# A change to a kernel

A Trainium2 kernel in raw Bass. Each change is traced through the code before it is run; then its result is given, and at the end why.

## The inputs

The reference program's inputs, by name, type and shape:

~~~text
x: float32 [2, 512, 128]
ctx_768: float32 [2, 154, 96]
mask_1x1xSxS2_bk0: bool [1, 1, 512, 154]
L0_xattn_ln_gamma: float32 [128]
L0_xattn_ln_beta: float32 [128]
L0_xattn_Wq: float32 [128, 1024]
L0_xattn_Wkv: float32 [96, 2048]
L0_xattn_Wo: float32 [1024, 128]
L0_xattn_bo: float32 [128]
L0_ffn_gate_w: float32 [8, 128]
L0_ffn_up_w: float32 [8, 128, 128]
L0_ffn_up_b: float32 [8, 128]
L0_ffn_down_w: float32 [8, 128, 128]
L0_ffn_down_b: float32 [8, 128]
L0_ffn_sh_up_w: float32 [128, 128]
L0_ffn_sh_up_b: float32 [128]
L0_ffn_sh_down_w: float32 [128, 128]
L0_ffn_sh_down_b: float32 [128]
L1_xattn_Wq: float32 [128, 512]
L1_xattn_Wk: float32 [96, 512]
L1_xattn_Wv: float32 [96, 512]
L1_xattn_Wo: float32 [512, 128]
L1_xattn_bo: float32 [128]
L1_ffn_Wq: float32 [128, 128]
L1_ffn_Wk: float32 [128, 128]
L1_ffn_Wv: float32 [128, 128]
L1_ffn_Wo: float32 [128, 128]
L1_ffn_g1: float32 [128]
L1_ffn_b1: float32 [128]
L1_ffn_g2: float32 [128]
L1_ffn_b2: float32 [128]
L1_ffn_Wg: float32 [128, 8]
L1_ffn_W1: float32 [8, 128, 64]
L1_ffn_W2: float32 [8, 64, 128]
~~~

## The kernel

This version passes the check below. Parts that the changes do not touch are left out, as marked.

~~~python
import struct
from contextlib import ExitStack
import concourse.bass as bass
from concourse import mybir
F32 = mybir.dt.float32
BF16 = mybir.dt.bfloat16
U32 = mybir.dt.uint32
ALU = mybir.AluOpType
ACT = mybir.ActivationFunctionType
AX = mybir.AxisListType
P = 128
EPS = 1e-5
# ... lines 13 to 15 left out
def build(nc, t, out):
    B, S, D = t["x"].shape
    _, T, C = t["ctx_768"].shape
    QT = S // P
# ... lines 20 to 25 left out
    E = t["L0_ffn_up_w"].shape[0]
# ... lines 27 to 38 left out
    with ctx:
        def sb(name, shape, dt=F32):
            return ctx.enter_context(nc.sbuf_tensor(name, shape, dt))
        def sem(name):
            return ctx.enter_context(nc.semaphore(name))
# ... lines 44 to 59 left out
        OT = late[:, 0:2 * S].rearrange("p (c s) -> p c s", s=S)
        xh = sb("xh", [P, B, QT, D])
        xT = sb("xT", [P, B, S])
        ident = sb("ident", [P, P])
        identb = sb("identb", [P, P], BF16)
        rows = sb("rows", [16, P])
        cols = sb("cols", [P, 16])
# ... lines 67 to 69 left out
        mv = sb("mv", [P, B, QT, 2])
        ve = sb("ve", [P, B, QT])
        rstd = sb("rstd", [P, B, QT])
# ... lines 73 to 85 left out
        xa = []
# ... lines 87 to 117 left out
        def hidden(n, b):
            if n == 0:
                return R1[:, (E + 1) * b:(E + 1) * (b + 1), :]
            return xa[1].space[:, E // 2 * S * b:E // 2 * S * (b + 1)].rearrange("p (c s) -> p c s", s=S)
# ... lines 122 to 129 left out
        gwr = sb("gwr", [E, D])
        gateT = sb("gateT", [P, E])
        dnb = sb("dnb", [E, D])
        Wg = sb("Wg", [P, E])
        W1 = sb("W1", [P, E, EH])
        W2 = sb("W2", [P, E // 2, D])
        lg = sb("lg", [P, B, QT, E])
        ex = sb("ex", [P, B, QT, E])
        g1 = sb("g1", [P, B, QT, 4])
        top = sb("top", [P, B, QT, 8])
        topi = sb("topi", [P, B, QT, 8], U32)
        topf = sb("topf", [P, B, QT, 8])
        iota = sb("iota", [P, E])
        iotai = sb("iotai", [P, E], mybir.dt.int32)
        oh = sb("oh", [P, B, QT, 2, E])
        comb = sb("comb", [P, B, QT, E])
        combT = xa[0].Wv[0:E, :].rearrange("p (b s) -> p b s", b=B)
        cr = sb("cr", [P, B, QT, E])
# ... lines 148 to 153 stand in the diff
        qkr = m.take(2 * S).rearrange("p (i s) -> p i s", i=2)
        stackq = [m.take(HS // 2 * S // 2, BF16).rearrange("p (c s) -> p c s", s=S) for _ in range(B)]
        stackk = [m.take(HS // 2 * S // 2, BF16).rearrange("p (c s) -> p c s", s=S) for _ in range(B)]
        TERMS = 6 * DS
        wide_v = QT * HS * STRIP
        m.used = xa[0].words - B * wide_v
        VS = [m.take(wide_v) for _ in range(B)]
# ... lines 161 to 168 left out
        pS = [ctx.enter_context(nc.psum_tensor(f"pS{i}", [P, 1024], F32)) for i in range(2)]
        pT = [ctx.enter_context(nc.psum_tensor(f"pT{i}", [P, 512], F32)) for i in range(2)]
        pC = [ctx.enter_context(nc.psum_tensor(f"pC{i}", [P, 512], F32)) for i in range(2)]
        BANK = {f"{r}{i}": b[i] for r, b in (("S", pS), ("T", pT), ("C", pC)) for i in range(2)}
        FULL = {n: sem(f"{n}_full") for n in BANK}
        FREE = {n: sem(f"{n}_free") for n in BANK}
        RING = {"S": ("S0", "S1"), "T": ("T0", "T1"), "C": ("C0", "C1"), "W": ("T0", "T1", "C1"), "A": ("C0",),
                "K": ("T0", "T1", "C0", "C1")}
        uses = {r: 0 for r in RING}
        turns = {n: 0 for n in BANK}
        at = {}
        W = {k: sem(f"ld_{k}") for k in ("x0", "x1", "ctx", "rows", "mask", "Wq0", "Wk0", "Wv0", "Wo0", "bo", "gate",
                                         "upw", "dnw", "Wq1", "Wk1", "Wv1", "Wo1", "Wg", "Ws", "W1", "W2")}
        ident_ready = sem("ident_ready")
        consts = sem("consts")
        ctx_ready = sem("ctx_ready")
        vt_pads = sem("vt_pads")
        exp_ready = sem("exp_ready")
        v_used = sem("v_used")
        p_ready = sem("p_ready")
        nm_ready = sem("nm_ready")
        stats_ready = sem("stats_ready")
        rstd_ready = sem("rstd_ready")
        xh_ready = sem("xh_ready")
        xb_ready = sem("xb_ready")
        mask_ready = sem("mask_ready")
        allow_ready = sem("allow_ready")
        mp_ready = sem("mp_ready")
        lg_ready = sem("lg_ready")
        ex_ready = sem("ex_ready")
        rounded = [sem("q_rounded"), sem("k_rounded")]
        thirds = [sem("q_thirds"), sem("k_thirds")]
        cparts_ready = sem("cparts_ready")
        kpads_ready = sem("kpads_ready")
        wqk_ready = sem("wqk_ready")
        vpads_ready = sem("vpads_ready")
        parked = [sem("q_parked"), sem("k_parked")]
        stacked = [sem("stacked_first"), sem("stacked_others")]
# ... lines 207 to 212 stand in the diff
        block = ctx.enter_context(nc.Block())
        units = [(b, g) for b in range(B) for g in range(HS // G4)]
        PARKS = (3, 4)
        STACK_LOADS = 4
        def filled(eng, key):
            bank, turn = at[key]
            eng.wait_ge(FULL[bank], turn + 1)
            return BANK[bank]
        def freed(key):
            return FREE[at[key][0]]
        def taken(eng, key):
            eng.wait_ge(freed(key), at[key][1] + 1)
# ... lines 225 to 229 left out
        def _(pe):
            mm = nc.tensor.matmul
            tr = nc.tensor.transpose
            def claim(ring, key):
                bank = RING[ring][uses[ring] % len(RING[ring])]
                assert key not in at, key
                at[key] = (bank, turns[bank])
                if turns[bank]:
                    pe.wait_ge(FREE[bank], turns[bank])
                uses[ring] += 1
                turns[bank] += 1
                return BANK[bank]
            def warm(ring, count):
                bank = RING[ring][uses[ring] % len(RING[ring])]
                if turns[bank]:
                    pe.wait_ge(FREE[bank], turns[bank])
                for _ in range(count):
                    mm(BANK[bank][:, 0:S].rearrange("p (q k) -> p q k", q=QT), identb[:, :],
                       identb[:, :].unsqueeze(1).broadcast_to([P, QT, P]), start=True, stop=True)
            def full(key):
                return FULL[at[key][0]]
            def xt(stage, b, ring="C"):
                pe.wait_ge(xh_ready, stage * B + b + 1)
# ... lines 253 to 255 left out
                last.then_inc(full(("xT", stage, b)), 1)
            def context():
                pe.wait_ge(ident_ready, 1)
                warm("K", 6)
                pe.wait_ge(W["ctx"], 32)
# ... lines 261 to 264 left out
                last.then_inc(full("ctxT"), 1)
            def columns():
                pe.wait_ge(W["rows"], 16 * 8)
                ps = claim("K", "cols")
                tr(ps[:, 0:15], rows[0:15, :], ident[0:15, 0:15]).then_inc(full("cols"), 1)
                pe.wait_ge(W["gate"], 16)
                ps = claim("K", "gateT")
                tr(ps[:, 0:E], gwr[:, :], ident[0:E, 0:E]).then_inc(full("gateT"), 1)
            def context_rows(a, what, cs, ring):
                n, w = a.n, {"k": a.Wk, "v": a.Wv}[what]
                if cs[0] == 0:
                    pe.wait_ge(W[f"W{what}{n}"], 16)
                    taken(pe, "ctxT")
                for c in cs:
                    ps = claim(ring, (what + "T", n, c))
                    mm(ps[:, 0:B * T].rearrange("p (b k) -> p b k", b=B), w[0:C, c * P:(c + 1) * P],
                       ctxT[:, :, :], start=True, stop=True).then_inc(full((what + "T", n, c)), 1)
            def folded_values(a, b, g):
                n = a.n
                if (b, g) == (0, 0):
                    pe.wait_ge(W[f"Wo{n}"], 16)
# ... lines 286 to 294 left out
                last.then_inc(full(("vo", n, b, g)), 1)
            def query(a, b, c, ring="T"):
                n = a.n
                if b == 0 and c == 0:
                    pe.wait_ge(W[f"Wq{n}"], 16)
# ... lines 300 to 302 left out
                mm(ps[:, :], a.Wq[:, c * P:(c + 1) * P], xT[:, b, :],
                   start=True, stop=True).then_inc(full(("q", n, b, c)), 1)
            def scores(a, t):
# ... lines 306 to 318 left out
                last.then_inc(full(("s", n, t)), 1)
            def turn(a, t):
# ... lines 321 to 325 left out
                last.then_inc(full(("pt", n, t)), 1)
            def turn_rests(a, row):
# ... lines 328 to 332 left out
                last.then_inc(full(("pr", n, row)), 1)
# ... lines 334 to 346 left out
            def values_rests(a, row):
# ... lines 348 to 354 left out
                last.then_inc(full(("o", n, row)), 1)
# ... lines 356 to 426 left out
            def gate(n, b, ring="C"):
                taken(pe, ("xT", 1 + 3 * n, b))
                if n == 0:
                    taken(pe, "gateT")
                else:
                    pe.wait_ge(W["Wg"], 16)
                ps = claim(ring, ("gate", n, b))
                for q in range(QT):
                    last = mm(ps[:, q * E:(q + 1) * E], xT[:, b, q * P:(q + 1) * P],
                              gateT[:, :] if n == 0 else Wg[:, :], start=True, stop=True)
                last.then_inc(full(("gate", n, b)), 1)
            def up0(b, k):
                if k == 0:
                    pe.wait_ge(W["upw"], 32)
# ... lines 441 to 443 left out
                last.then_inc(full(("up", 0, b, k)), 1)
            def up1(b, e):
                if e == 0:
                    pe.wait_ge(W["W1"], 16)
# ... lines 448 to 451 left out
                last.then_inc(full(("up", 1, b, e)), 1)
            def weight_rows(n, b, ring="C"):
# ... lines 454 to 458 left out
                last.then_inc(full(("cT", n, b)), 1)
                if n == 0:
# ... lines 461 to 463 left out
                    last.then_inc(full(("combT", b)), 1)
            def weights(n, b, e):
                taken(pe, ("cT", n, b))
                if (n, b, e) == (0, 0, 0):
                    pe.wait_ge(consts, 1)
                if n == 0:
                    ps = claim("T", ("cb", n, b, e))
                    last = mm(ps[:, :], selc[:, e, :], cT[:, b, :], start=True, stop=True)
                else:
                    ps = claim("S", ("cb", n, b, e))
                    for i in range(4):
                        last = mm(ps[EH * (i % 2):EH * (i % 2 + 1), S * (i // 2):S * (i // 2 + 1)],
                                  selc[:, 4 * e + i, 0:EH], cT[:, b, :], start=True, stop=True)
                last.then_inc(full(("cb", n, b, e)), 1)
            def downs(n, b, e, qs=range(QT)):
                first, last_e = (-2, E - 1) if n == 0 else (0, E // 2 - 1)
                if e == first and qs[0] == 0:
                    claim("S", ("dn", n, b))
                    pe.wait_ge(W["dnw"] if n == 0 else W["W2"], 48 if n == 0 else 16)
                ps = BANK[at[("dn", n, b)][0]]
                if e == -2:
                    taken(pe, ("combT", b))
                elif e == -1:
                    taken(pe, ("up", n, b, E // 2))
                elif n == 0:
                    taken(pe, ("cb", n, b, e))
                else:
                    taken(pe, ("cb", n, b, e // 2))
                for q in qs:
                    t_ = slice(q * P, (q + 1) * P)
                    if e == -2:
                        h, w = combT[:, b, t_], dnb[:, :]
                    else:
                        k = e % (E + 1) if n == 0 else e
                        h, w = hidden(n, b)[:, k, t_], dnw[:, k, :] if n == 0 else W2[:, k, :]
                    last = mm(ps[:, q * D:(q + 1) * D], h, w, start=(e == first and q == 0),
                              stop=(e == last_e), skip_group_check=True)
                if e == last_e and qs[-1] == QT - 1:
                    last.then_inc(full(("dn", n, b)), 1)
            def ffn0():
# ... lines 504 to 514 left out
                gate(0, 1)
# ... lines 516 to 518 left out
                weights(0, 0, 0)
                weights(0, 0, 1)
                for b in range(B):
                    downs(0, b, -2)
                    downs(0, b, -1)
                    for e in range(E):
                        downs(0, b, e)
                        if b == 0 and e == 3:
                            weight_rows(0, 1)
                        if e + 2 < E:
                            weights(0, b, e + 2)
                        elif b == 0:
                            weights(0, 1, e + 2 - E)
                        if b == 1 and e == 2:
                            xt(2, 0)
                        if b == 1 and e == 4:
                            query(xa[1], 0, 0, "C")
                            query(xa[1], 0, 1, "C")
                        if b == 1 and e == 5:
                            scores(xa[1], 0)
                            query(xa[1], 0, 2, "C")
                            query(xa[1], 0, 3, "C")
            def ffn1_first(u, kt):
# ... lines 542 to 547 stand in the diff
                    up1(0, 0)
                if (u, kt) == (0, 3):
                    up1(0, 1)
                if (u, kt) == (1, 1):
                    weight_rows(1, 0, "W")
                if u == 1 and kt >= 2:
# ... lines 554 to 573 stand in the diff
                pe.wait_ge(W["Ws"], 64)
                pe.wait_ge(wqk_ready, 2)
                taken(pe, ("xT", 3, b))
                ps = claim("S", ("qk", b))
                for i in range(2):
                    last = mm(ps[:, S * i:S * (i + 1)], Wqk[:, i, :], xT[:, b, :], start=True, stop=True)
                last.then_inc(full(("qk", b)), 1)
            def self_vs(b):
                ps = claim("T", ("vs", b))
                for q in range(QT):
                    last = mm(ps[:, q * D:(q + 1) * D], xT[:, b, q * P:(q + 1) * P], Ws[:, 2, :],
                              start=True, stop=True)
                last.then_inc(full(("vs", b)), 1)
            def self_attention():
                uu, G = units, HS // G4
                pairs = iter([(u, k) for u in range(len(uu)) for k in range(8)])
                def score_pair():
# ... lines 591 to 597 left out
                    ps = claim("S", ("ss", u, k))
# ... lines 599 to 602 left out
                    last.then_inc(full(("ss", u, k)), 1)
                def values(u, kt, pv):
# ... lines 605 to 609 left out
                    last.then_inc(full(("spv", u)) if kt == QT - 1 else p_used, 1)
                def maxima(u):
# ... lines 612 to 616 left out
                    last.then_inc(full(("smT", u)), 1)
                def back(u):
# ... lines 619 to 622 left out
                    last.then_inc(full(("sO", u)), 1)
                def row_outT(b):
# ... lines 625 to 628 left out
                    last.then_inc(full(("onT", b)), 1)
                def row_project(b):
# ... lines 631 to 635 left out
                    last.then_inc(full(("sproj", b)), 1)
# ... lines 637 to 649 left out
                for u in range(len(uu)):
# ... lines 651 to 654 left out
                    for kt in range(QT):
                        for j in range(G4):
                            c, r = (G4 * g + j) // 2, slice(64 * (j % 2), 64 * (j % 2) + TERMS + 2)
                            ps = claim("W", ("sst", u, kt, j))
                            mm(ps[:, :], stackk[b][r, c, kt * P:(kt + 1) * P], stackq[b][r, c, :],
                               start=True, stop=True).then_inc(full(("sst", u, kt, j)), 1)
# ... lines 661 to 666 left out
                            if j == 2 and kt == 1:
                                pv = claim("A", ("spv", u))
# ... lines 669 to 677 left out
                        if u < len(uu) - 1:
                            ffn1_first(u, kt)
                        else:
                            downs(1, 0, kt, (2, 3))
                    values(u, QT - 1, pv)
                back(len(uu) - 1)
                warm("W", 4)
# ... lines 685 to 691 stand in the diff
            columns()
            xt(0, 0, "K")
            context_rows(xa[0], "k", range(2, 4), "K")
            cross0()
            ffn0()
            cross1()
# ... lines 698 to 700 left out
        def _(act):
            A = nc.scalar
            cp = A.copy
            def xt(stage, b):
                ps = filled(act, ("xT", stage, b))
                if stage in (0, 3, 4):
                    c = {0: 0, 3: 2, 4: 4}[stage]
                    if (stage, b) == (0, 0):
                        taken(act, "cols")
                    A.activation(xT[:, b, :], ps[:, :], ACT.Identity, bias=cols[:, c + 1:c + 2],
                                 scale=cols[:, c:c + 1]).then_inc(freed(("xT", stage, b)), 1)
                else:
                    cp(xT[:, b, :], ps[:, :]).then_inc(freed(("xT", stage, b)), 1)
            def context_rows(a, what, cs):
                for c in cs:
                    ps = filled(act, (what + "T", a.n, c))
                    if what == "k":
                        last = cp(a.KT[:, c, :, :].rearrange("p b k -> p (b k)"), ps[:, 0:B * T])
# ... lines 719 to 723 left out
                    last.then_inc(freed((what + "T", a.n, c)), 1)
            def folded_values(a, b, g):
                ps = filled(act, ("vo", a.n, b, g))
                cp(a.VO[:, b, g, :, :].rearrange("p k d -> p (k d)"), ps[:, 0:(G4 + 1) * D])\
                    .then_inc(freed(("vo", a.n, b, g)), 1)
            def query(a, b, c):
                ps = filled(act, ("q", a.n, b, c))
                A.activation(a.QT[b][:, c, :], ps[:, :], ACT.Copy, scale=a.scale).then_inc(freed(("q", a.n, b, c)), 1)
            def self_round(b, k):
                for i in range(2):
# ... lines 734 to 740 left out
                    cp(qk[i][k], src).then_inc(rounded[i], 1)
            def self_vs(b):
                ps = filled(act, ("vs", b))
                act.wait_ge(vpads_ready, b + 1)
                cp(VS[b][:, :, :, 0:DS], ps[:, :].rearrange("p (q h d) -> p q h d", q=QT, h=HS))\
                    .then_inc(freed(("vs", b)), 1)
            def exponentials(a, t):
# ... lines 748 to 761 left out
                for j in range(G4):
                    c, m = 512 * (j % 2) + T * (j // 2), 2 * (j % 2) + j // 2
                    last = A.activation(prob[:, k % PSLOTS, j * T:(j + 1) * T], ps[:, c:c + T], ACT.Exp,
                                        bias=nm[:, k % 4, m:m + 1], accum_out=z[:, k % 4, j:j + 1])
                last.then_inc(freed(("s", n, t)), 1)
            def copy_turned(a, t):
# ... lines 768 to 771 left out
                cp(turned[:, k % 3, :], ps[:, :]).then_inc(freed(("pt", n, t)), 1)
# ... lines 773 to 823 left out
            def gate(n, b):
                act.wait_ge(lg_ready, B * n + b + 1)
                A.activation(ex[:, b, :, :], ex[:, b, :, :], ACT.Exp).then_inc(ex_ready, 1)
            def up0(b, k):
                ps = filled(act, ("up", 0, b, k))
                for i, e in enumerate(range(2 * k, min(2 * k + 2, E + 1))):
                    last = A.activation(hidden(0, b)[:, e, :], ps[:, S * i:S * (i + 1)], ACT.Silu,
                                        bias=cols[:, 6 + e:7 + e])
                last.then_inc(freed(("up", 0, b, k)), 1)
            def up1(b, e):
                ps = filled(act, ("up", 1, b, e))
                A.activation(hidden(1, b)[:, 2 * e:2 * e + 2, :].rearrange("p e s -> p (e s)"), ps[:, :],
                             ACT.Relu).then_inc(freed(("up", 1, b, e)), 1)
            def weight_rows(n, b):
                ps = filled(act, ("cT", n, b))
                cp(cT[:, b, :], ps[0:3 * E, 0:256].bitcast(BF16)).then_inc(freed(("cT", n, b)), 1)
                if n == 0:
                    ps = filled(act, ("combT", b))
                    cp(combT[:, b, :], ps[0:E, :]).then_inc(freed(("combT", b)), 1)
            def ffn0():
# ... lines 844 to 846 left out
                gate(0, 1)
# ... lines 848 to 851 left out
                A.activation(spare[:, :], mhalf[:, 0:1], ACT.Exp)
# ... lines 853 to 857 left out
            def ffn1_first(u, kt):
                u -= len(units) - 3
                if (u, kt) == (0, 0):
                    xt(4, 0)
                if (u, kt) == (0, 2):
                    up1(0, 0)
                if (u, kt) == (0, 3):
                    gate(1, 0)
                    up1(0, 1)
# ... lines 867 to 877 stand in the diff
                    ps = filled(act, ("smT", u))
                    if u >= 2:
                        act.wait_ge(mrow_ready, 16 * 4 * (u - 1))
                    cp(mT[:, u % 2, :], ps[0:8, 0:256].bitcast(BF16)).then_inc(freed(("smT", u)), 1)
                def back(u):
                    ps = filled(act, ("spv", u))
                    cp(OS[:, u % 2, :], ps[:, :]).then_inc(freed(("spv", u)), 1)
                def row_outT(b):
                    ps = filled(act, ("onT", b))
                    cp(OT[:, b, :], ps[:, :]).then_inc(freed(("onT", b)), 1)
# ... lines 888 to 892 left out
                for u in range(len(uu)):
# ... lines 894 to 896 left out
                    for kt in range(QT):
                        if u:
                            if kt < QT - 1:
                                act.wait_ge(p_used, 3 * (u - 1) + kt + 1)
                            else:
                                filled(act, ("spv", u - 1))
                        for j in range(G4):
                            ps = filled(act, ("sst", u, kt, j))
                            A.activation(PT[:, 4 * kt + j, :], ps[:, :], ACT.Exp, scale=SSCALE)\
                                .then_inc(freed(("sst", u, kt, j)), 1)
# ... lines 907 to 913 left out
            act.dma_start(ctxm[:, :, :], t["ctx_768"][:, 0:P, :].rearrange("b k c -> k b c")).then_inc(W["ctx"], 16)
            act.dma_start(ctxr[0:R, :, :], t["ctx_768"][:, P:T, :].rearrange("b k c -> k b c")).then_inc(W["ctx"], 16)
            act.dma_start(xa[0].Wk[0:C, :], t["L0_xattn_Wkv"][:, 0:H0 * DH]).then_inc(W["Wk0"], 16)
            act.dma_start(xa[0].Wq[:, :], t["L0_xattn_Wq"]).then_inc(W["Wq0"], 16)
            act.dma_start(xa[0].Wv[0:C, :], t["L0_xattn_Wkv"][:, H0 * DH:2 * H0 * DH]).then_inc(W["Wv0"], 16)
            ps = filled(act, "ctxT")
            cp(ctxT[:, :, :], ps[0:C, 0:B * T].rearrange("c (b k) -> c b k", b=B)).then_inc(freed("ctxT"), 1)
            context_rows(xa[0], "k", (0,))
            ps = filled(act, "cols")
            cp(cols[:, 0:15], ps[:, 0:15]).then_inc(freed("cols"), 1)
            ps = filled(act, "gateT")
            cp(gateT[:, :], ps[:, 0:E]).then_inc(freed("gateT"), 1)
# ... lines 926 to 933 left out
        def _(dve):
            V = nc.vector
            tt = V.tensor_tensor
            def seq(ins):
                link(dve, "dve", ins)
            def statistics(stage, b):
                src = y if stage == 4 else x
                if stage == 0:
                    dve.wait_ge(W[f"x{b}"], 16)
# ... lines 943 to 947 left out
                ins.then_inc(stats_ready, 1)
            def normalise(stage, b):
                src = y if stage == 4 else x
                dve.wait_ge(rstd_ready, B * stage + b + 1)
                r = r2 if stage == 0 else rstd
                for q in range(QT):
                    ins = V.tensor_scalar(xh[:, b, q, :], src[:, b, q, :], mv[:, b, q, 0:1], r[:, b, q:q + 1],
                                          ALU.subtract, ALU.mult)
                ins.then_inc(xh_ready, 1)
            def context_rows(a, what, cs):
                for c in cs:
# ... lines 959 to 967 left out
                    ins.then_inc(freed((what + "T", a.n, c)), 1)
            def folded_values(a, b, g):
                ps = filled(dve, ("vo", a.n, b, g))
                V.tensor_copy(a.VO[:, b, g, :, :].rearrange("p k d -> p (k d)"), ps[:, 0:(G4 + 1) * D])\
                    .then_inc(freed(("vo", a.n, b, g)), 1)
            def query(a, b, c):
                ps = filled(dve, ("q", a.n, b, c))
                V.tensor_scalar(a.QT[b][:, c, :], ps[:, :], a.scale, None, ALU.mult)\
                    .then_inc(freed(("q", a.n, b, c)), 1)
            def self_rest(b):
# ... lines 978 to 981 left out
                last.then_inc(freed(("qk", b)), 1)
# ... lines 983 to 990 left out
            def maxima(a, t):
                n, k = a.n, a.t0 + t
                ps = filled(dve, ("s", n, t))
                if n == 0:
# ... lines 995 to 1004 left out
                    ins.then_inc(freed(("s", n, t)), 1)
                    return
                V.tensor_reduce(nm[:, k % 4, :], ps[:, :].rearrange("p (i k) -> p i k", i=2)[:, :, 0:2 * T].rearrange(
                    "p i (j k) -> p i j k", j=2), AX.X, ALU.max, negate=True).then_inc(nm_ready, 1)
            def divide(a, t):
# ... lines 1010 to 1016 left out
                tt(o, o, rz[:, k % 4, :].unsqueeze(2).broadcast_to([P, G4, T]), ALU.mult).then_inc(p_ready, 1)
            def copy_rests(a, row):
                n = a.n
                ps = filled(dve, ("pr", n, row))
                V.tensor_copy(rests[0:REST, (a.r0 + row) % 2, 0:a.G * P], ps[0:REST, 0:a.G * P])\
                    .then_inc(freed(("pr", n, row)), 1)
            def row_sum(a, row):
                n, b, q = a.n, row // QT, row % QT
                if q == 0:
                    dve.wait_ge(xb_ready, B * 2 * n + b + 1)
                ps = filled(dve, ("o", n, row))
                tt(x[:, b, q, :], ps[:, 0:D], x[:, b, q, :], ALU.add).then_inc(freed(("o", n, row)), 1)
# ... lines 1029 to 1031 left out
                if q == QT - 1:
                    ins.then_inc(stats_ready, 1)
# ... lines 1034 to 1093 left out
            def logits(n, b):
                l = lg[:, b, :, :]
                ps = filled(dve, ("gate", n, b))
                V.tensor_copy(l.rearrange("p q e -> p (q e)"), ps[:, 0:QT * E]).then_inc(freed(("gate", n, b)), 1)
                taken(dve, ("gate", n, b))
                seq(V.tensor_reduce(g1[:, b, :, 0], l, AX.X, ALU.max))
                tt(ex[:, b, :, :], l, g1[:, b, :, 0:1].broadcast_to([P, QT, E]), ALU.subtract).then_inc(lg_ready, 1)
            def gate(n, b):
                e_, z = ex[:, b, :, :], g1[:, b, :, 1:2]
                wide = [P, QT, E]
                dve.wait_ge(ex_ready, B * n + b + 1)
                if n == 0:
                    seq(V.tensor_reduce(g1[:, b, :, 1], e_, AX.X, ALU.add))
                    seq(V.reciprocal(g1[:, b, :, 1], g1[:, b, :, 1]))
                    seq(tt(e_, e_, z.broadcast_to(wide), ALU.mult))
                    ranked = ex
                else:
                    ranked = lg
                for q in range(QT):
                    seq(V.max(top[:, b, q, :], ranked[:, b, q, :]))
                    seq(V.max_index(topi[:, b, q, :], top[:, b, q, :], ranked[:, b, q, :]))
                seq(V.tensor_copy(topf[:, b, :, :], topi[:, b, :, :]))
                if n == 0 and b == 0:
                    dve.wait_ge(consts, 1)
                for k in range(2):
                    ins = tt(oh[:, b, :, k, :], iota[:, :].unsqueeze(1).broadcast_to(wide),
                             topf[:, b, :, k:k + 1].broadcast_to(wide), ALU.is_equal)
                    seq(ins)
                seq(tt(oh[:, b, :, 0, :], oh[:, b, :, 0, :], oh[:, b, :, 1, :], ALU.add))
                c = comb[:, b, :, :]
                seq(tt(c, e_, oh[:, b, :, 0, :], ALU.mult))
                seq(V.tensor_reduce(g1[:, b, :, 2], c, AX.X, ALU.add))
                if n == 0:
                    seq(V.tensor_scalar(g1[:, b, :, 2], g1[:, b, :, 2], 1e-20, None, ALU.add))
                seq(V.reciprocal(g1[:, b, :, 3], g1[:, b, :, 2]))
                ins = tt(c, c, g1[:, b, :, 3:4].broadcast_to(wide), ALU.mult)
                seq(ins)
                p1, p2, p3 = (cparts[:, b, :, k, :] for k in range(3))
                r = cr[:, b, :, :]
                seq(V.tensor_copy(p1, c))
                seq(tt(r, c, p1, ALU.subtract))
                seq(V.tensor_copy(p2, r))
                tt(p3, r, p2, ALU.subtract).then_inc(cparts_ready, 1)
            def weights(n, b, e):
                ps = filled(dve, ("cb", n, b, e))
                if e == 0:
                    ups = E // 2 + 1 if n == 0 else 2
                    taken(dve, ("up", n, b, ups - 1))
                    taken(dve, ("up", n, b, ups - 2))
                h = hidden(n, b)[:, e, :] if n == 0 else \
                    hidden(n, b)[:, 2 * e:2 * e + 2, :].rearrange("p e s -> p (e s)")
                tt(h, h, ps[:, :], ALU.mult).then_inc(freed(("cb", n, b, e)), 1)
            def downs(n, b):
                dve.wait_ge(xb_ready, B * (1 + 2 * n) + b + 1)
                ps = filled(dve, ("dn", n, b))
                row = x[:, b, :, :].rearrange("p q d -> p (q d)")
                tt(row, row, ps[:, 0:S], ALU.add).then_inc(freed(("dn", n, b)), 1)
            def ffn0():
                context_rows(xa[1], "k", range(4))
                normalise(1, 1)
# ... lines 1154 to 1157 left out
                logits(0, 1)
                gate(0, 0)
                gate(0, 1)
                for e in range(2 * E):
                    weights(0, e // E, e % E)
                    if e == E + 1:
                        downs(0, 0)
                        taken(dve, ("dn", 0, 0))
                        statistics(2, 0)
                    if e == E + 2:
                        normalise(2, 0)
                maxima(xa[1], 0)
                query(xa[1], 0, 3)
                downs(0, 1)
            def ffn1_first(u, kt):
                u -= len(units) - 3
                if (u, kt) == (0, 1):
                    logits(1, 0)
                if (u, kt) == (0, 3):
# ... lines 1177 to 1190 stand in the diff
                def maxima(count):
                    for _ in range(count):
                        u, k = next(pairs, (None, None))
                        if u is None:
                            return
                        ps = filled(dve, ("ss", u, k))
                        j = 2 * (k % 2)
                        V.tensor_reduce(mx[:, u % 2, k // 2, j:j + 2], ps[:, :].rearrange("p (i k) -> p i k", i=2),
                                        AX.X, ALU.max).then_inc(freed(("ss", u, k)), 1)
                def back(u):
                    b, g = uu[u]
                    ps = filled(dve, ("sO", u))
                    v = ps[:, :].rearrange("p (q j d) -> p q j d", q=QT, j=G4)
                    z = zs[:, u % 2, :, :]
                    seq(V.reciprocal(z, v[:, :, :, DS]))
                    tt(On[:, :, G4 * g:G4 * (g + 1), :], v[:, :, :, 0:DS],
                       z.unsqueeze(3).broadcast_to([P, QT, G4, DS]), ALU.mult).then_inc(freed(("sO", u)), 1)
                def row_project(b):
                    ps = filled(dve, ("sproj", b))
                    dve.wait_ge(y_ready, b + 1)
                    row = y[:, b, :, :].rearrange("p q d -> p (q d)")
                    tt(row, ps[:, 0:S], row, ALU.add).then_inc(freed(("sproj", b)), 1)
                    taken(dve, ("sproj", b))
# ... lines 1214 to 1219 left out
                for u in range(len(uu)):
                    b, g = uu[u]
                    for kt in range(QT):
                        maxima(1)
                        if kt == 0 and u:
                            back(u - 1)
                        maxima(1)
                        if u and g == 0 and kt == 2:
                            row_project(b - 1)
                        if u and g == 0 and kt == 3:
                            normalise(4, b - 1)
# ... lines 1231 to 1237 stand in the diff
            clear(0, 2)
            statistics(0, 0)
            clear(2, 3)
            normalise(0, 0)
            clear(3, 4)
            context_rows(xa[0], "k", (1,))
            dve.wait_ge(W["mask"], 16)
            V.tensor_scalar(maskb[:, :, :].rearrange("p q k -> p (q k)"),
                            masku[:, :, :].rearrange("p q k -> p (q k)"), -BLOCKED, BLOCKED, ALU.mult, ALU.add)\
# ... lines 1247 to 1255 left out
        def _(pool):
            G = nc.gpsimd
            def seq(ins):
                link(pool, "pool", ins)
            for m in (ident, identb):
                seq(G.memset(m[:, :], 0.0))
            seq(G.affine_select(out=identb[:, :], in_=identb[:, :], compare_op=ALU.not_equal, fill=1.0, base=0,
                                pattern=[[-1, P]], channel_multiplier=1))
            G.affine_select(out=ident[:, :], in_=ident[:, :], compare_op=ALU.not_equal, fill=1.0, base=0,
# ... lines 1265 to 1269 left out
            def norm(stage, b):
                pool.wait_ge(stats_ready, B * stage + b + 1)
                half = mhalf[:, 0:QT]
                if stage in TWICE:
                    seq(G.tensor_scalar(v2[:, b, :], mv[:, b, :, 1], 1.0 + EPS, EPS * EPS, ALU.mult, ALU.add))
                    ins = G.tensor_tensor(r2[:, b, :], v2[:, b, :], half, ALU.pow)
                else:
                    seq(G.tensor_scalar(ve[:, b, :], mv[:, b, :, 1], EPS, None, ALU.add))
                    ins = G.tensor_tensor(rstd[:, b, :], ve[:, b, :], half, ALU.pow)
                ins.then_inc(rstd_ready, 1)
            def add_bias(stage, b):
                pool.wait_ge(xh_ready, B * stage + b + 1)
                if stage == 0 and b == 0:
                    pool.wait_ge(W["bo"], 48)
# ... lines 1284 to 1287 left out
                G.tensor_tensor(o, o, bo[:, stage, :].unsqueeze(1).broadcast_to([P, QT, D]), ALU.add)\
                    .then_inc(xb_ready, 1)
# ... lines 1290 to 1300 left out
            pool.wait_ge(rstd_ready, 1)
            norm(0, 1)
            pool.wait_ge(rstd_ready, B)
            add_bias(0, 0)
            add_bias(0, 1)
            pool.wait_ge(xb_ready, B)
            expert_selections()
            pool.wait_ge(W["Ws"], 64)
# ... lines 1309 to 1319 left out
            pool.wait_ge(xb_ready, 3 * B)
# ... lines 1321 to 1323 left out
            for b in range(B):
                seq(G.memset(VS[b][:, :, :, DS:STRIP], 0.0))
                G.memset(VS[b][:, :, :, DS:DS + 1], 1.0).then_inc(vpads_ready, 1)
                pool.wait_ge(vpads_ready, b + 1)
            for b in range(B):
                r = slice(32, 64)
                seq(G.memset(stackk[b][r, :, :].bitcast(F32), MINUS_ONES))
# ... lines 1331 to 1333 left out
            def parts(u):
                taken(pool, ("ss", u, 7))
                m, r = mx[:, u % 2, :, :], mr[:, u % 2, :, :]
                hi, lo = (mparts[:, u % 2, :, a, :] for a in range(2))
                seq(G.tensor_copy(hi, m))
                seq(G.tensor_tensor(r, m, hi, ALU.subtract))
                G.tensor_copy(lo, r).then_inc(mp_ready, 1)
            def normalise_twice(b):
                norm(3, b)
                pool.wait_ge(rstd_ready, 3 * B + b + 1)
                for r, dst, ready in ((r2, xh, xh_ready), (rstd, y, y_ready)):
                    if r is rstd:
                        seq(G.tensor_scalar(ve[:, b, :], mv[:, b, :, 1], EPS, None, ALU.add))
                        seq(G.tensor_tensor(rstd[:, b, :], ve[:, b, :], mhalf[:, 0:QT], ALU.pow))
                    for q in range(QT):
                        ins = G.tensor_scalar(dst[:, b, q, :], x[:, b, q, :], mv[:, b, q, 0:1], r[:, b, q:q + 1],
                                              ALU.subtract, ALU.mult)
# ... lines 1351 to 1361 stand in the diff
        def _(sp):
            def load(dst, src, name):
                sp.dma_start(dst, src).then_inc(W[name], 16)
            def row(v):
                return v.rearrange("(a d) -> a d", a=1)
            load(x[:, 0, :, :], t["x"][0].rearrange("(q p) d -> p q d", p=P), "x0")
            for i, k in enumerate(("L0_xattn_ln_gamma", "L0_xattn_ln_beta", "L1_ffn_g1", "L1_ffn_b1",
# ... lines 1369 to 1374 left out
            load(gwr[:, :], t["L0_ffn_gate_w"], "gate")
# ... lines 1376 to 1379 left out
            load(xa[1].Wk[0:C, :], t["L1_xattn_Wk"], "Wk1")
            load(xa[1].Wv[0:C, :], t["L1_xattn_Wv"], "Wv1")
# ... lines 1382 to 1392 left out
            def fill_stacks(b):
                for i, j, to in ((0, 0, slice(0, 3)), (1, 0, slice(0, 4, 3)), (1, 0, slice(5, 6)), (0, 1, slice(3, 5)),
                                 (1, 1, slice(1, 5, 3)), (0, 2, slice(5, 6)), (1, 2, slice(2, 3))):
                    sp.wait_ge(rounded[i] if j < 2 else thirds[i], (2 * b + j if j < 2 else b) + 1)
                    dst = scratch[b, i, to].rearrange("r p s -> p r s")
                    src = qk[i][j].unsqueeze(1).broadcast_to([P, dst.shape[1], S])
                    sp.dma_start(dst, src).then_inc(parked[i], 16)
                for k, cs in enumerate((slice(0, 2), slice(2, HS // 2))):
                    for i in range(2):
                        if k == 0:
                            sp.wait_ge(parked[i], 16 * PARKS[i] * (b + 1))
                            if i == 1:
                                sp.wait_ge(kpads_ready, b + 1)
                        for par in range(2):
# ... lines 1407 to 1409 left out
                            sp.dma_start(dst, src[:, cs, :]).then_inc(stacked[k], 16)
            def fill_maxima(u):
                b, g = units[u]
                taken(sp, ("smT", u))
                for part in range(2):
                    for pair in range(2):
                        m0 = G4 * part + 2 * pair
                        sp.dma_start(stackq[b][48 + part:P:64, 2 * g + pair, :], mT[m0:m0 + 2, u % 2, :])\
                            .then_inc(mrow_ready, 16)
            fill_stacks(0)
            fill_maxima(0)
# ... lines 1421 to 1430 stand in the diff
        "L0_ffn_sh_down_b", "L1_xattn_Wq", "L1_xattn_Wk", "L1_xattn_Wv", "L1_xattn_Wo", "L1_xattn_bo",
        "L1_ffn_Wq", "L1_ffn_Wk", "L1_ffn_Wv", "L1_ffn_Wo", "L1_ffn_g1", "L1_ffn_b1", "L1_ffn_g2", "L1_ffn_b2",
        "L1_ffn_Wg", "L1_ffn_W1", "L1_ffn_W2"]
def kernel(**inputs):
    import numpy as _np
    import concourse.bacc as _bacc
    from concourse import mybir as _mybir
# ... lines 1438 to 1450 left out
~~~

## The check

Each version is built for the chip and then run in the instruction-level simulator with its race detector on. The run must end, and the outputs must be finite and agree with the reference within bounds. A version can fail by a data race, a semaphore race, a deadlock, NaN or inf, wrong values, a read of memory that it has not written, or a refusal by the build. The simulator fills memory that was never written with NaN and refuses most reads of bytes that still belong to an earlier tile. The race detector takes semaphore waits and drains, with what follows from them, as order. Queue order serves between TensorE's matmuls and transposes, except in the row-tile case below; on another engine it does not order a compute instruction's write after an earlier compute instruction's read, whatever the distance. It also counts as data races, when nothing orders them, two engines on one PSUM bank and 32-partition quadrant, reads included; two matmuls from different row tiles of one tiling mode into one bank and quadrant; and two Pool instructions in which different Q7 cores both read or both write the same 16 partitions, the cores being counted from each operand's start partition. A wait on an engine's compute instruction covers its earlier compute instructions. Most reads of SBUF or PSUM bytes last written under another tensor's name are refused, padding included.

## Change 1, to the kernel above

~~~diff
--- before.py
+++ after.py
@@ -148,6 +148,12 @@
         cparts = sb("cparts", [P, B, QT, 3, E], BF16)
         selc = xa[0].Wk[0:3 * E, S:2 * S].bitcast(BF16).rearrange("p (e k) -> p e k", k=P)
         Ws = sb("Ws", [P, 4, D])
+        ones, beta = (xa[1].Wv[:, P * i:P * (i + 1)] for i in range(2))
+        gated = xa[1].Wv[:, 2 * P:2 * P + E]
+        shifts = xa[1].Wv[:, 2 * P + E:2 * P + 3 * E]
+        nmean = xa[1].Wv[:, 3 * P:3 * P + QT]
+        nmr = xa[1].Wv[:, 3 * P + QT:3 * P + 2 * QT]
+        meant = xa[1].Wv[:, 3 * P + 2 * QT:3 * P + 2 * QT + QT * E].rearrange("p (q e) -> p q e", q=QT)
         m = Room(xa[0].space)
         y = m.take(B * QT * D).rearrange("p (b q d) -> p b q d", b=B, q=QT)
         qk = [[m.take(S // 2, BF16) for _ in range(3)] for _ in range(2)]
@@ -207,6 +213,11 @@
         y_ready = sem("y_ready")
         mrow_ready = sem("mrow_ready")
         p_used = sem("p_used")
+        gated_ready = sem("gated_ready")
+        nmr_ready = sem("nmr_ready")
+        h_ready = sem("h_ready")
+        dn_half = sem("dn_half")
+        x_half = sem("x_half")
         stored = sem("stored")
         chain = {e: sem(f"{e}_chain") for e in ("dve", "act", "pool")}
         links = dict.fromkeys(chain, 0)
@@ -542,6 +553,11 @@
                 u -= len(units) - 3
                 if (u, kt) == (0, 0):
                     xt(4, 0, "W")
+                if (u, kt) == (2, 0):
+                    pe.wait_ge(gated_ready, 1)
+                    ps = claim("W", "shifts")
+                    mm(ps[:, 0:E], ones, gated, start=True, stop=True)
+                    mm(ps[:, E:2 * E], beta, Wg[:, :], start=True, stop=True).then_inc(full("shifts"), 1)
                 if (u, kt) == (0, 1):
                     gate(1, 0, "S")
                 if (u, kt) == (0, 2):
@@ -554,20 +570,39 @@
                     weights(1, 0, kt - 2)
                 if u == 2:
                     downs(1, 0, kt, (0, 1))
+            def last_downs(e, qs):
+                if e == 0:
+                    claim("S", ("dn", 1, 1))
+                ps = BANK[at[("dn", 1, 1)][0]]
+                pe.wait_ge(h_ready, e + 1)
+                for q in qs:
+                    c = 512 * (q // 2) + D * (q % 2)
+                    last = mm(ps[:, c:c + D], hidden(1, 1)[:, e, q * P:(q + 1) * P], W2[:, e, :],
+                              start=(e == 0 and q % 2 == 0), stop=(e == E // 2 - 1), skip_group_check=True)
+                return last
             def ffn1_last():
+                taken(pe, ("sproj", 1))
+                ps = claim("C", ("yT", 1))
+                for q in range(QT):
+                    last = tr(ps[:, q * P:(q + 1) * P], y[:, 1, q, :], ident[:, :])
+                last.then_inc(full(("yT", 1)), 1)
+                taken(pe, ("yT", 1))
+                ps = claim("C", ("gate", 1, 1))
+                for q in range(QT):
+                    last = mm(ps[:, q * E:(q + 1) * E], OT[:, 0, q * P:(q + 1) * P], gated, start=True, stop=True)
+                last.then_inc(full(("gate", 1, 1)), 1)
+                warm("A", 6)
                 xt(4, 1)
-                warm("C", 4)
-                gate(1, 1)
                 for e in range(2):
                     up1(1, e)
-                warm("C", 8)
                 weight_rows(1, 1)
                 warm("C", 3)
                 for e in range(2):
                     weights(1, 1, e)
-                warm("C", 5)
-                for e in range(E // 2):
-                    downs(1, 1, e)
+                for e in range(E // 2 - 1):
+                    last_downs(e, range(QT))
+                last_downs(E // 2 - 1, (0, 1)).then_inc(dn_half, 1)
+                last_downs(E // 2 - 1, (2, 3)).then_inc(full(("dn", 1, 1)), 1)
             def self_xt(b):
                 xt(3, b, "T")
             def self_qk(b):
@@ -685,7 +720,7 @@
                 row_outT(B - 1)
                 warm("W", 4)
                 row_project(B - 1)
-                warm("C", 20)
+                warm("C", 3)
             context()
             warm("C", 6)
             context_rows(xa[0], "k", range(0, 2), "K")
@@ -867,11 +902,21 @@
                 if (u, kt) == (1, 1):
                     weight_rows(1, 0)
             def ffn1_last():
+                ps = filled(act, ("yT", 1))
+                cp(OT[:, 0, :], ps[:, :]).then_inc(freed(("yT", 1)), 1)
+                act.wait_ge(nmr_ready, 1)
+                for q in range(QT):
+                    last = A.activation(xh[:, 1, q, :], y[:, 1, q, :], ACT.Identity, bias=nmr[:, q:q + 1],
+                                        scale=rstd[:, 1, q:q + 1])
+                last.then_inc(xh_ready, 1)
+                gate(1, 1)
                 xt(4, 1)
-                gate(1, 1)
                 for e in range(2):
                     up1(1, e)
                 weight_rows(1, 1)
+                taken(act, ("dn", 1, 1))
+                act.dma_start(out[1].rearrange("(q p) d -> p q d", p=P)[:, 2:4, :], x[:, 1, 2:4, :])\
+                    .then_inc(stored, 16)
             def self_attention():
                 uu, G = units, HS // G4
                 def maxima(u):
@@ -1177,14 +1222,40 @@
                     gate(1, 0)
                 if u == 1 and kt >= 2:
                     weights(1, 0, kt - 2)
+                if (u, kt) == (2, 1):
+                    V.tensor_copy(shifts, filled(dve, "shifts")[:, 0:2 * E]).then_inc(freed("shifts"), 1)
+                    taken(dve, "shifts")
                 if (u, kt) == (2, 3):
                     downs(1, 0)
             def ffn1_last():
-                logits(1, 1)
+                dve.wait_ge(stats_ready, B * 5)
+                wide, l = [P, QT, E], lg[:, 1, :, :]
+                seq(tt(meant, mv[:, 1, :, 0:1].broadcast_to(wide),
+                       shifts[:, 0:E].unsqueeze(1).broadcast_to(wide), ALU.mult))
+                ps = filled(dve, ("gate", 1, 1))
+                tt(l, ps[:, 0:QT * E].rearrange("p (q e) -> p q e", q=QT), meant, ALU.subtract)\
+                    .then_inc(freed(("gate", 1, 1)), 1)
+                taken(dve, ("gate", 1, 1))
+                dve.wait_ge(rstd_ready, B * 5)
+                seq(tt(l, l, rstd[:, 1, :].unsqueeze(2).broadcast_to(wide), ALU.mult))
+                seq(tt(l, l, shifts[:, E:2 * E].unsqueeze(1).broadcast_to(wide), ALU.add))
+                seq(V.tensor_reduce(g1[:, 1, :, 0], l, AX.X, ALU.max))
+                tt(ex[:, 1, :, :], l, g1[:, 1, :, 0:1].broadcast_to(wide), ALU.subtract).then_inc(lg_ready, 1)
                 gate(1, 1)
                 for e in range(2):
-                    weights(1, 1, e)
-                downs(1, 1)
+                    ps = filled(dve, ("cb", 1, 1, e))
+                    taken(dve, ("up", 1, 1, e))
+                    for i in range(2):
+                        h = hidden(1, 1)[:, 2 * e + i, :]
+                        tt(h, h, ps[:, S * i:S * (i + 1)], ALU.mult).then_inc(h_ready, 1)
+                dve.wait_ge(xb_ready, B * 4)
+                ps = BANK[at[("dn", 1, 1)][0]]
+                dve.wait_ge(dn_half, 1)
+                o = x[:, 1, 0:2, :].rearrange("p q d -> p (q d)")
+                tt(o, o, ps[:, 0:2 * D], ALU.add).then_inc(x_half, 1)
+                filled(dve, ("dn", 1, 1))
+                o = x[:, 1, 2:4, :].rearrange("p q d -> p (q d)")
+                tt(o, o, ps[:, 512:512 + 2 * D], ALU.add).then_inc(freed(("dn", 1, 1)), 1)
             def self_attention():
                 uu, G = units, HS // G4
                 pairs = iter([(u, k) for u in range(len(uu)) for k in range(8)])
@@ -1231,7 +1302,6 @@
                         ffn1_first(u, kt)
                 back(len(uu) - 1)
                 row_project(B - 1)
-                normalise(4, B - 1)
             quarter = B * xa[0].G * BLOCK // 4
             def clear(i, j):
                 V.memset(vt_all[:, quarter * i:quarter * j], 0.0).then_inc(vt_pads, 1)
@@ -1351,11 +1421,23 @@
                     ins.then_inc(ready, 1)
             normalise_twice(0)
             normalise_twice(1)
+            pool.wait_ge(W["Wg"], 16)
+            seq(G.memset(ones, 1.0))
+            seq(G.tensor_scalar(beta, ones, cols[:, 5:6], None, ALU.mult))
+            G.tensor_scalar(gated, Wg[:, :], cols[:, 4:5], None, ALU.mult).then_inc(gated_ready, 1)
+            pool.wait_ge(gated_ready, 1)
             per = len(units) // B
             for b in range(B):
                 for u in range(b * per + 2 * b, min((b + 1) * per + 2, B * per)):
                     parts(u)
+                if b:
+                    pool.wait_ge(stats_ready, B * 5)
+                    seq(G.tensor_scalar(nmean, mv[:, 1, :, 0], -1.0, None, ALU.mult))
                 norm(4, b)
+                if b:
+                    pool.wait_ge(rstd_ready, B * 5)
+                    G.tensor_tensor(nmr, nmean, rstd[:, 1, :], ALU.mult).then_inc(nmr_ready, 1)
+                    pool.wait_ge(nmr_ready, 1)
                 pool.wait_ge(xh_ready, B * 4 + b + 1)
                 G.tensor_tensor(x[:, b, :, :], x[:, b, :, :], y[:, b, :, :], ALU.add).then_inc(xb_ready, 1)
         @block.sync
@@ -1421,10 +1503,11 @@
             fill_stacks(1)
             for u in range(1, len(units)):
                 fill_maxima(u)
-            for b in range(B):
-                taken(sp, ("dn", 1, b))
-                sp.dma_start(out[b].rearrange("(q p) d -> p q d", p=P), x[:, b, :, :]).then_inc(stored, 16)
-            sp.wait_ge(stored, 16 * B)
+            taken(sp, ("dn", 1, 0))
+            sp.dma_start(out[0].rearrange("(q p) d -> p q d", p=P), x[:, 0, :, :]).then_inc(stored, 16)
+            sp.wait_ge(x_half, 1)
+            sp.dma_start(out[1].rearrange("(q p) d -> p q d", p=P)[:, 0:2, :], x[:, 1, 0:2, :]).then_inc(stored, 16)
+            sp.wait_ge(stored, 16 * 3)
 _INS = ["x", "ctx_768", "mask_1x1xSxS2_bk0", "L0_xattn_ln_gamma", "L0_xattn_ln_beta", "L0_xattn_Wq",
         "L0_xattn_Wkv", "L0_xattn_Wo", "L0_xattn_bo", "L0_ffn_gate_w", "L0_ffn_up_w", "L0_ffn_up_b",
         "L0_ffn_down_w", "L0_ffn_down_b", "L0_ffn_sh_up_w", "L0_ffn_sh_up_b", "L0_ffn_sh_down_w",
~~~

### Trace

1. Hunks in the diff's order.
 - Allocation: `ones`, `beta`, `gated`, `shifts`, `nmean`, `nmr`, `meant` become column views of `xa[1].Wv`.
 - Semaphores: `gated_ready`, `nmr_ready`, `h_ready`, `dn_half`, `x_half`.
 - PE `ffn1_first`: claims "shifts" on ring W, two matmuls.
 - PE `last_downs` and `ffn1_last`: a transposed y ("yT"), gate logits from raw y, `warm("A", 6)`, downs split into halves over two banks of an S tensor.
 - PE tail: `warm("C", 20)` becomes 3.
 - ACT `ffn1_last`: copies yT to `OT[:, 0, :]`, normalises `xh[:, 1]`, issues one store.
 - DVE: copies `shifts`, computes logits algebraically, multiplies hidden rows one by one with `h_ready`, adds the result in halves; `normalise(4, B - 1)` is gone.
 - Pool: builds `ones`, `beta`, `gated`, `nmean`, `nmr`.
 - SP: two stores, `stored` awaited at 48.

2. Views. DS: `TERMS = 6 * DS`, and the maxima rows start at 48, so DS = 8. Four 128-column query tiles fill S = 512. With E = 8, `gated` ends at 264, `shifts` at 280, `nmean` starts at 384, `meant` covers 392 to 424. `context_rows(xa[1], "k", range(4))` uses 512 columns of the sibling weight, so 424 is plausible for Wv; its allocation is left out. The views do not overlap each other.

3. Are those bytes free when Pool writes them? The old readers of Wv are cross-attention matmuls on PE. Pool reaches the memset after `normalise_twice(1)`, whose `norm` waits on stage 3 `stats_ready`, downstream of the cross-attention results. Each view has a writer before its reader: `ones` by memset, `beta` and `gated` by Pool tensor_scalar, `shifts` by DVE. `pe.wait_ge(gated_ready, 1)` precedes the matmuls, and `seq` orders `ones` before `beta`.

4. Formula. The old logits are Wg applied to `xT`, with scale `cols[4]` and bias `cols[5]` for stage 4. The new ones are (y·gated − mean·shift0)·rstd + shift1, where shift0 sums gamma·Wg and shift1 sums beta·Wg over partitions. The algebra agrees. The two matmuls with `start=True` into columns 0:8 and 8:16 do not accumulate afterwards, so the second one's clearing of bits costs nothing.

5. `xh_ready`. The tenth increment moves from DVE to ACT. Can ACT's arrive before the ninth? The ninth is DVE's `normalise(4, 0)` in the loop. DVE later does `row_project(1)`, PE does `taken(pe, ("sproj", 1))`, then yT, and ACT starts with `filled(act, ("yT", 1))`. That chain orders them. ACT's read of `nmr` and `rstd` follows `act.wait_ge(nmr_ready, 1)`, and Pool waits `rstd_ready` at 10 before computing `nmr`.

6. The start of `ffn1_last`. PE transposes y into a C bank, ACT copies and frees it, PE waits with `taken`, then computes the gate. DVE takes the gate after `stats_ready` 10 and frees it with `.then_inc(freed(("gate", 1, 1)), 1)`. `warm("A", 6)` waits for C0 to be free; if the gate sits in C0, DVE needs nothing later from PE to release it. ACT writes `xh` before waiting for `lg_ready` 4, so PE's `xt(4, 1)` is not held in a circle.

7. Removed DVE calls and their increments. The old path was `weights(1, 1, e)`, whose last line is `tt(h, h, ps[:, :], ALU.mult).then_inc(freed(("cb", n, b, e)), 1)`. The replacement is `tt(h, h, ps[:, S * i:S * (i + 1)], ALU.mult).then_inc(h_ready, 1)` for i = 0, 1. So h_ready goes 1, 2, 3, 4, matching `pe.wait_ge(h_ready, e + 1)` for e = 0..3. Nothing in the new loop increments `freed(("cb", 1, 1, e))`. Does anything wait for it?

8. Claims on ring S near the end. `weights(1, 1, 0)` runs `claim("S", ("cb", n, b, e))`, `weights(1, 1, 1)` claims the next, and `last_downs(0, ...)` runs `claim("S", ("dn", 1, 1))`. Ring S has two banks, S0 and S1, and no other S claim stands between these three; `warm` does not raise `uses`. So "dn" falls on the bank that held ("cb", 1, 1, 0).

9. Run `claim` by hand. Let turns of that bank be k when cb 0 is claimed. It waits FREE ≥ k, then turns becomes k + 1. At the dn claim, `if turns[bank]: pe.wait_ge(FREE[bank], turns[bank])` waits for FREE ≥ k + 1. Each turn supplies one increment: `taken` waits for turn + 1 of its own key, which counts one release per turn. FREE therefore stands at k. The missing release is cb 0's.

10. Could another printed line supply it? The next release on that bank is DVE's `.then_inc(freed(("dn", 1, 1)), 1)`, which stands after `filled(dve, ("dn", 1, 1))` and after `dve.wait_ge(dn_half, 1)`. Both are raised only by `last_downs` matmuls behind the blocked claim. ACT's release of `("up", 1, 1, e)` belongs to earlier turns. SP waits on `x_half`, ACT on `taken(act, ("dn", 1, 1))`. Every engine stops on PE, and PE on a count that none will raise.

11. Remaining places. The split of dn at columns 0 and 512 keeps each half in its own 2 KiB bank, and `start` on q 0 and q 2 opens each bank once; so DVE's read of the first half after `dn_half` would not collide with q 2 and 3. The `stored` total of 48 equals three DMAs. `x_half` covers the first-half write. `xb_ready` at 8 is the old value.

12. Weighing. The algebra, the Wv views and the handover of `xh_ready` hold on the printed lines. The lost release of ("cb", 1, 1, 0) is met on every schedule, since the claim order and counts are fixed at build. The forecast is a hang: PE stops at the claim for ("dn", 1, 1), and DVE, ACT and SP stop behind it.

Verdict before the run: it deadlocks (chance of passing: 3 in 100).

### Result

The version failed with a data race.

~~~text
RaceCondition: Single-core race (core 0)
WRITE(xT) without proper synchronization with prior op READ(xT) which is PE instruction #1577, but this WRITE is only synchronized with PE instructions through #1573.
Prior Instruction I-2462 :  PE Matmult out=[dt.float32@pS1_set+512:[[1024, 128], [1, 512]]] in=[dt.float32@xT_set+512:[[1024, 128], [1, 512]], dt.float32@W1_set+384:[[512, 128], [1, 128]]] start_tensor_calc=True stop_tensor_calc=True tile_size=(128, 128) tile_position=(0, 0)  update:S[S1_full]++1
Current Instruction I-3416 : ACT Activation wait:S[C1_full]>=68 out=[dt.float32@xT_set+512:[[1024, 128], [1, 512]]] in=[dt.float32@pC1_set:[[512, 128], [1, 512]], dt.float32@cols_set+5:[[16, 128], [1, 1]], dt.float32@cols_set+4:[[16, 128], [1, 1]], 0] func=ActivationFunctionType.Identity  update:S[C1_free]++1
~~~

## Trying a fix

ACT's I-3416 writes `xT[:, 1, :]` in `xt(4, 1)` after `C1_full` 68, which covers PE only through #1573, evidently the transposes. PE's #1577, reading `W1` at 384 and raising `S1_full`, is the last matmul of `up1(1, 1)`; it ran before the copy it needs. Formerly `gate(1, 1)` stood between, and its `taken(pe, ("xT", 1 + 3 * n, b))` made PE wait. The change removed that call; the new gate reads `OT`. PE needs that wait after `xt(4, 1)`, ahead of both `up1` calls. Steps 7 to 10 found a second fault, hidden here: `("cb", 1, 1, e)` is never released. Each pair's second multiply must release its bank, and PE can take that release as the odd row's signal; `h_ready` then counts even rows.

~~~diff
--- before.py
+++ after.py
@@ -575,5 +575,8 @@
                     claim("S", ("dn", 1, 1))
                 ps = BANK[at[("dn", 1, 1)][0]]
-                pe.wait_ge(h_ready, e + 1)
+                if e % 2:
+                    taken(pe, ("cb", 1, 1, e // 2))
+                else:
+                    pe.wait_ge(h_ready, e // 2 + 1)
                 for q in qs:
                     c = 512 * (q // 2) + D * (q % 2)
@@ -594,4 +597,5 @@
                 warm("A", 6)
                 xt(4, 1)
+                taken(pe, ("xT", 4, 1))
                 for e in range(2):
                     up1(1, e)
@@ -1248,5 +1252,6 @@
                     for i in range(2):
                         h = hidden(1, 1)[:, 2 * e + i, :]
-                        tt(h, h, ps[:, S * i:S * (i + 1)], ALU.mult).then_inc(h_ready, 1)
+                        tt(h, h, ps[:, S * i:S * (i + 1)], ALU.mult)\
+                            .then_inc(freed(("cb", 1, 1, e)) if i else h_ready, 1)
                 dve.wait_ge(xb_ready, B * 4)
                 ps = BANK[at[("dn", 1, 1)][0]]
~~~

PE now starts `up1` only after ACT has released `("xT", 4, 1)`, and ACT needs nothing later from PE for that. The claim of `("dn", 1, 1)` finds the release of `("cb", 1, 1, 0)`; rows 0 and 2 wait for `h_ready` 1 and 2, rows 1 and 3 for the two bank releases. Each turn gets one release. The remaining risk is in left-out lines, such as where `xa[1].Wv` lies, and in the tail, which has not yet run. Chance of passing: 85 in 100.

The patched version passed the check.

The run confirms that the three hunks together pass, though not on a chip; none was run alone, so the lost release rests on the claim arithmetic. The patch cures both faults. It keeps the change's halves and row-wise multiplies; the row 0 matmuls still follow both multiplies of `("cb", 1, 1, 0)`, because their claim reuses that bank, so `h_ready` 1 adds nothing there. No further place needs mending in the printed lines.

## Why change 1 failed

The deciding rule is that engines are ordered only by semaphores, which the Trainium skill's overview page states; before the change, the `taken` inside PE's `gate(1, 1)` protected these reads. The second rule is that every claimed turn of a bank needs one release before its next claim, formerly given by `weights(1, 1, e)`. A chip could be harmed by the race too: PE may multiply stale or half-written activations. No chip run shows it.

The trace in hindsight. Step 7 went through the removed calls of DVE alone; no step listed the waits inside PE's removed `gate(1, 1)`. Step 6 checked that `xt(4, 1)` could not hang, but did not ask whether `up1` still followed ACT's write of `xT`. Comparing the printed `gate` with the only wait that `up1` prints, `pe.wait_ge(W["W1"], 16)`, would have raised the fault, though part of `up1` is left out.

The lost release in steps 7 to 10 holds on the printed lines, but the race ended the run before the claim could show it. Step 12 ranked the hang first without asking what PE and ACT do before that claim.

To carry over. When a call is removed from one engine's stream, list every wait and every increment inside it. Name, for each later instruction on that engine, which remaining wait still covers the buffers it reads or writes, and, for each lost increment that a later wait counts, what supplies it now. Rank a later hang behind any race that earlier instructions meet first.
